# A change to a kernel

A Trainium2 kernel in raw Bass. Each change is traced through the code before it is run; then its result is given, and at the end why.

## The inputs

The reference program's inputs, by name, type and shape:

~~~text
x: float32 [2, 256, 128]
ctx_1024: float32 [2, 512, 128]
L0_xattn_Wq: float32 [128, 128]
L0_xattn_bq: float32 [128]
L0_xattn_Wk: float32 [128, 128]
L0_xattn_bk: float32 [128]
L0_xattn_Wv: float32 [128, 128]
L0_xattn_bv: float32 [128]
L0_xattn_Wo: float32 [128, 128]
L0_xattn_bo: float32 [128]
L0_ffn_w_red: float32 [128, 16]
L0_ffn_wg: float32 [8, 16]
L0_ffn_w1: float32 [8, 128, 512]
L0_ffn_b1: float32 [8, 512]
L0_ffn_w2: float32 [8, 512, 128]
L0_ffn_b2: float32 [8, 128]
L1_xattn_wq: float32 [128, 128]
L1_xattn_wk: float32 [64, 128]
L1_xattn_wv: float32 [64, 128]
L1_xattn_wo: float32 [128, 128]
L1_xattn_ln_gamma: float32 [128]
L1_xattn_ln_beta: float32 [128]
L1_ffn_router_W: float32 [128, 15]
L1_ffn_router_b: float32 [15]
L1_ffn_sW1: float32 [128, 128]
L1_ffn_sb1: float32 [128]
L1_ffn_sW2: float32 [128, 128]
L1_ffn_sb2: float32 [128]
L1_ffn_eW1: float32 [15, 128, 128]
L1_ffn_eb1: float32 [15, 128]
L1_ffn_eW2: float32 [15, 128, 128]
L1_ffn_eb2: float32 [15, 128]
~~~

## The kernel

This version passes the check below. Parts that the changes do not touch are left out, as marked.

~~~python
from contextlib import ExitStack
import numpy as np
import concourse.bass as bass
from concourse import mybir
F32 = mybir.dt.float32
BF16 = mybir.dt.bfloat16
U32 = mybir.dt.uint32
ALU = mybir.AluOpType
ACT = mybir.ActivationFunctionType
AX = mybir.AxisListType.X
P = 128
D = 128
B = 2
R = 2
NQ = R * P
NK = 512
KT = NK // P
H = 16
DH = D // H
NG = H // 4
E0, F0, GD = 8, 512, 16
FC = F0 // P
E1 = 15
TOP = 3
QSCALE = float(1.0 / np.sqrt(DH))
LN_EPS = 1e-5
MAGIC = 1.5 * 2.0 ** 23
TWO_ONES = float(np.array([0x3F803F80], np.uint32).view(np.float32)[0])
LOWEST = -3.0e38
MARK = 3.0e38
K_PART = (0, 1, 2, 0, 1, 0)
Q_PART = (0, 0, 0, 1, 1, 2)
K_RUNS = ((0, 3, 0, True), (3, 2, 0, True), (5, 1, 0, True))
Q_RUNS = ((0, 3, 0, False), (3, 2, 1, False), (5, 1, 2, False))
SHIFT_ROW = 8 * len(K_PART)
def value_head(layer, s):
    a, p = divmod(s, 8)
    return 2 * p + a if layer == 0 else 2 * (p // 2) + a
def key_group(layer, s):
    return s % 8 if layer == 0 else (s % 8) // 2
def build_schedule():
    steps = []
    def attention(layer, first, last, extra):
        g0, g1 = 8 * layer, 8 * layer + 8
        for g in range(first, last):
            for i in range(4):
                if i == 1 and g0 <= g + 1 < g1:
                    steps.append(("max_rows", g + 1))
                if g0 <= g + 2 < g1:
# ... lines 50 to 86 left out
    })
    def experts0(b, extra):
        for e in range(-1, E0):
            for q in range(2):
                if e + 1 < E0:
                    steps.append(("hidden0", b, e + 1, q))
                if e >= 0:
                    steps.append(("output0", b, e, q))
                steps.extend(extra.get((e, q), []))
# ... lines 96 to 133 left out
    })
    def experts1(b, extra):
        for e in range(-2, E1 + 1):
            if e + 2 <= E1:
                steps.append(("hidden1", b, e + 2))
            if e >= 0:
                steps.append(("output1", b, e, 0))
                steps.append(("output1", b, e, 1))
            steps.extend(extra.get(e, []))
        steps.append(("store", b))
# ... lines 144 to 154 left out
    experts1(1, {})
    return steps
SCHEDULE = build_schedule()
X_FILLS = {
# ... lines 159 to 165 left out
X_COUNT = {}
# ... lines 167 to 171 left out
ORDER = {}
for _s in SCHEDULE:
    ORDER.setdefault(_s[0], []).append(_s)
def nth(*step):
    return ORDER[step[0]].index(step) + 1
def transformer(nc, x, ctx, Wq, bq, Wk, bk, Wv, bv, Wo, bo, w_red, wg, w1, b1, w2, b2, wq1, wk1, wv1, wo1,
                gamma, beta, rW, rb, sW1, sb1, sW2, sb2, eW1, eb1, eW2, eb2, out):
    with ExitStack() as stack:
        def sb(name, shape, dt=F32):
            return stack.enter_context(nc.sbuf_tensor(name, shape, dt))
        def sem(name):
            return stack.enter_context(nc.semaphore(name))
# ... lines 184 to 199 left out
        hn = sb("hn", [P, B, R, D])
        hT = sb("hT", [P, B, NQ])
        att = sb("att", [P, B, R, D])
        attT = sb("attT", [P, B, NQ])
        acc = sb("acc", [P, B, R, D])
        bst = sb("bst", [P, R, 6])
        mv = sb("mv", [P, R, 2])
# ... lines 207 to 236 left out
        K = [sb("K0", [P, B, 8, NK], BF16), sb("K1", [P, B, 4, NK], BF16)]
        Q = [sb(f"Q{n}", [P, B, H, NQ], BF16) for n in range(2)]
        V = [sb("V0", [P, B, KT, H, 32]), sb("V1", [P, B, KT, 8, 32])]
# ... lines 240 to 243 left out
        rsum = sb("rsum", [P, R, H])
        hid = prob[:, :, 0, :, :]
        hid1 = prob[:, 0, 0, :, :]
        w1s = sb("w1s", [P, E0, F0])
        w2s = sb("w2s", [P, E0, FC, D])
        b1r = sb("b1r", [E0 * FC, P])
        b1T = sb("b1T", [P, E0 * FC])
# ... lines 251 to 260 left out
        top0 = sb("top0", [P, R, 8])
        oh0 = sb("oh0", [P, B, R, E0])
        ntop0 = sb("ntop0", [P, B, R])
        lgk0 = sb("lgk0", [P, B, R, E0])
        ge0 = sb("ge0", [P, B, R, E0])
        gsum0 = sb("gsum0", [P, B, R])
        score0 = sb("score0", [P, B, R])
        ohT = sb("ohT", [E0, NQ])
        place = K[0][:, :, :, :].rearrange("p b g k -> p (b g k)").bitcast(F32)
        e1w, e2w = (place[:, n * (E1 + 1) * D:(n + 1) * (E1 + 1) * D].rearrange("p (e d) -> p e d", d=D) for n in range(2))
        e1r = sb("e1r", [E1 + 1, D])
        e1T = sb("e1T", [P, E1 + 1])
        e2r = sb("e2r", [E1 + 1, D])
        rWs = sb("rWs", [P, E1])
        lg1 = sb("lg1", [P, R, E1 + 5])
        rep1 = sb("rep1", [P, R, 8])
        mr1 = sb("mr1", [P, R, E1 + 5])
        top1 = sb("top1", [P, R, 8])
        sel1 = sb("sel1", [P, R, E1])
        ntop1 = sb("ntop1", [P, R])
        ge1 = sb("ge1", [P, R, E1])
        gsum1 = sb("gsum1", [P, R])
        rsum1 = sb("rsum1", [P, R])
        cw = sb("cw", [P, B, R, E1 + 1])
        cwT = sb("cwT", [E1 + 1, NQ])
        k_dram = [[nc.dram_tensor(f"k_dram{n}{b}", [6, 2, 64 // (n + 1), NK], BF16, kind="Internal").ap() for b in range(B)]
                  for n in range(2)]
        q_dram = [[nc.dram_tensor(f"q_dram{n}{b}", [6, 2, 64, NQ], BF16, kind="Internal").ap() for b in range(B)]
                  for n in range(2)]
        SA = [stack.enter_context(nc.psum_tensor(f"SA{n}", [P, 512], F32)) for n in range(2)]
        SB = [stack.enter_context(nc.psum_tensor(f"SB{n}", [P, 512], F32)) for n in range(2)]
        OB = stack.enter_context(nc.psum_tensor("OB", [P, 512], F32))
        MB = stack.enter_context(nc.psum_tensor("MB", [P, 512], F32))
        X = [stack.enter_context(nc.psum_tensor(f"X{n}", [P, 512], F32)) for n in range(2)]
        YB = [OB, MB]
        HB = [SB[0], SB[1], SA[0], SA[1]]
        in_x, in_ctx, in_w0, in_bias0 = [sem("in_x0"), sem("in_x1")], [sem("in_ctx0"), sem("in_ctx1")], sem("in_w0"), sem("in_bias0")
        in_bo, in_gb, in_w1n = sem("in_bo"), sem("in_gb"), sem("in_w1n")
        in_route, in_f0, in_f1 = sem("in_route"), sem("in_f0"), sem("in_f1")
        s_ident, s_const, s_pfill, s_vfill = sem("s_ident"), sem("s_const"), sem("s_pfill"), sem("s_vfill")
        x_full = [sem("x0_full"), sem("x1_full")]
        x_read = [sem("x0_read"), sem("x1_read")]
        s_sa_full, s_sa_max = sem("s_sa_full"), sem("s_sa_max")
        s_mb_full, s_mb_read, s_shift = sem("s_mb_full"), sem("s_mb_read"), sem("s_shift")
        s_sb_full, s_exp = sem("s_sb_full"), sem("s_exp")
        s_ob_full, s_ob_read = sem("s_ob_full"), sem("s_ob_read")
        s_kp, s_qp = sem("s_kp"), sem("s_qp")
        s_kwr = [[sem(f"s_kwr{n}{b}") for b in range(B)] for n in range(2)]
        s_qwr = [[sem(f"s_qwr{n}{b}") for b in range(B)] for n in range(2)]
        s_kst = [[sem(f"s_kst{n}{b}") for b in range(B)] for n in range(2)]
        s_qst = [[sem(f"s_qst{n}{b}") for b in range(B)] for n in range(2)]
        s_stats, s_rstd, s_norm, s_sq, s_rms, s_quant = (sem("s_stats"), sem("s_rstd"), sem("s_norm"), sem("s_sq"),
                                                         sem("s_rms"), sem("s_quant"))
        s_xres, s_bqs = sem("s_xres"), sem("s_bqs")
        s_csq, s_cstat, s_cq = sem("s_csq"), sem("s_cstat"), sem("s_cq")
        s_wabs, s_walpha, s_wtern = sem("s_wabs"), sem("s_walpha"), sem("s_wtern")
        s_wgsq, s_wgnorm, s_wgn = sem("s_wgsq"), sem("s_wgnorm"), sem("s_wgn")
        s_pick, s_gate, s_cw = sem("s_pick"), sem("s_gate"), sem("s_cw")
        s_h0_full, s_h0, s_y0_full, s_y0 = sem("s_h0_full"), sem("s_h0"), sem("s_y0_full"), sem("s_y0")
        s_h1_full, s_h1, s_y1_full, s_y1 = sem("s_h1_full"), sem("s_h1"), sem("s_y1_full"), sem("s_y1")
        s_end0 = sem("s_end0")
        s_stored = sem("s_stored")
        s_v, s_p = sem("s_v"), sem("s_p")
        GQ = 8 * 2
        stage_in = {"q0": xin, "f0": x1, "q1": x2, "o1": att, "f1": x3}
        def fill_view(t):
            return t.rearrange("p g k -> p (g k)").bitcast(F32)
        def xread(bank, *step):
            return x_read[bank], X_COUNT[bank, step]
        def split_group(g):
            return g // 8, g % 8 // NG, g % NG
        block = stack.enter_context(nc.Block())
        @block.sync
        def _(sp):
            sp.dma_start(xin[:, 0, :, :], x[0].rearrange("(r p) d -> p r d", p=P)).then_inc(in_x[0], 16)
            for b in range(B):
                sp.dma_start(cx[:, b * KT:(b + 1) * KT, :], ctx[b].rearrange("(k p) d -> p k d", p=P)).then_inc(in_ctx[b], 16)
                if b == 0:
                    sp.dma_start(xin[:, 1, :, :], x[1].rearrange("(r p) d -> p r d", p=P)).then_inc(in_x[1], 16)
            def stack_rows(parts, runs, dram, dst, written, done):
                rows, _, cols = parts.shape
                for j, m, part, rising in runs:
                    src = parts[:, part:part + m, :] if rising else parts[:, part:part + 1, :].broadcast_to([rows, m, cols])
                    sp.dma_start(dram[j:j + m].rearrange("m a r c -> (a r) m c"), src).then_inc(written, 16)
                sp.wait_ge(written, 16 * len(runs))
                for a in range(2):
                    sp.dma_start(dst(a)[64 * a:64 * a + SHIFT_ROW].rearrange("r s c -> r (s c)"),
                                 dram[:, a].rearrange("j (d s) c -> j d (s c)", d=DH)).then_inc(done, 16)
            for step in SCHEDULE:
                kind = step[0]
                if kind == "kproj":
                    _, n, b = step
                    sp.wait_ge(s_kp, nth(*step))
                    if (n, b) == (0, 0):
                        sp.wait_ge(s_const, 1)
                    else:
                        sp.wait_ge(s_pfill, 2 if n == 0 else 5)
                    stack_rows(kp[0:P // (n + 1), :, :], K_RUNS, k_dram[n][b], lambda a: K[n][:, b, :, :], s_kwr[n][b], s_kst[n][b])
                elif kind == "qproj":
                    _, n, b = step
                    sp.wait_ge(s_qp, nth(*step))
                    if (n, b) == (0, 0):
                        sp.wait_ge(s_const, 4)
                    else:
                        sp.wait_ge(s_pfill, 3 if n == 0 else 6)
                    stack_rows(qp[:, :, :], Q_RUNS, q_dram[n][b], lambda a: Q[n][:, b, 8 * a:8 * a + 8, :], s_qwr[n][b], s_qst[n][b])
                elif kind == "max_rows":
                    n, b, g = split_group(step[1])
                    row = 64 * (g // 2) + SHIFT_ROW
                    sp.wait_ge(s_mb_read, step[1] + 1)
                    sp.wait_ge(s_sa_full, 8 * (step[1] + 1))
                    sp.dma_start(Q[n][row:row + 1, b, 4 * g:4 * g + 4, :], nm[:, step[1] % 2, :]).then_inc(s_shift, 16)
                elif step == ("hidden0", 0, 0, 0):
                    sp.wait_ge(s_sb_full, 8 * 8)
                    sp.dma_start(e1w[:, 0:E1, :], eW1.rearrange("e d h -> d e h")).then_inc(in_f1, 16)
                    sp.dma_start(e1w[:, E1, :], sW1).then_inc(in_f1, 16)
                    sp.dma_start(e2w[:, 0:E1, :], eW2.rearrange("e h d -> h e d")).then_inc(in_f1, 16)
                    sp.dma_start(e2w[:, E1, :], sW2).then_inc(in_f1, 16)
                elif kind == "store":
                    b = step[1]
                    sp.wait_ge(s_y1, (b + 1) * (E1 + 1) * R)
                    sp.dma_start(out[b].rearrange("(r p) d -> p r d", p=P), acc[:, b, :, :]).then_inc(s_stored, 16)
            sp.wait_ge(s_stored, 16 * B)
        @block.gpsimd
        def _(pool):
            count = [0]
            def then(ins):
                count[0] += 1
                ins.then_inc(s_p, 1)
                pool.wait_ge(s_p, count[0])
# ... lines 391 to 395 left out
            pool.wait_ge(s_vfill, 2)
            pool.dma_start(bias3[:, 0:1], bq.rearrange("(p a d) -> a d p", p=8, a=2), allow_slow_non_contiguous=True).then_inc(in_bias0, 16)
            pool.dma_start(bias3[:, 1:2], bk.rearrange("(p a d) -> a d p", p=8, a=2), allow_slow_non_contiguous=True).then_inc(in_bias0, 16)
            pool.dma_start(bias3[:, 2:3], bv.rearrange("(p o) -> p o", o=1)).then_inc(in_bias0, 16)
            pool.dma_start(bo_b[:, :], bo.rearrange("(o d) -> o d", o=1).broadcast_to([P, D])).then_inc(in_bo, 16)
            for step in SCHEDULE:
                kind = step[0]
                if kind == "stats":
# ... lines 404 to 406 left out
                    pool.tensor_tensor(rstd[:, :], vareps[:, :], expo[:, 0:R], ALU.pow).then_inc(s_rstd, 1)
                elif kind == "norm" and step[1] in ("q1", "o1"):
                    pool.wait_ge(s_sq, NORMQ.index(step) + 1)
                    then(pool.tensor_scalar(ms[:, :], sumsq[:, :], 1.0 / D, 1e-6, ALU.mult, ALU.add))
                    pool.tensor_tensor(rms[:, :], ms[:, :], expo[:, 0:R], ALU.pow).then_inc(s_rms, 1)
                elif kind == "kproj" and step == ("kproj", 0, 0):
                    pool.memset(V[0][:, 0].rearrange("p k h c -> p (k h c)"), 1.0).then_inc(s_pfill, 1)
                    pool.memset(fill_view(K[0][:, 1]), TWO_ONES).then_inc(s_pfill, 1)
# ... lines 415 to 456 left out
        def _(act):
            for n, w in enumerate((Wk, Wq, Wv, Wo)):
                act.dma_start(w0n[:, n, :], w).then_inc(in_w0, 16)
            for step in SCHEDULE:
# ... lines 461 to 485 left out
                elif kind == "bias_turn":
# ... lines 487 to 489 left out
                    for h in range(2):
                        e = slice(h * E0 // 2, (h + 1) * E0 // 2)
                        act.dma_start(w1s[:, e, :], w1[e].rearrange("e d f -> d e f")).then_inc(in_f0, 16)
                        act.dma_start(w2s[:, e, :, :].rearrange("p e c d -> p (e c) d"),
                                      w2[e].rearrange("e (c f) d -> f (e c) d", c=FC)).then_inc(in_f0, 16)
                elif kind == "kproj":
                    _, n, b = step
                    act.wait_ge(x_full[0], X_COUNT[0, step])
                    if n == 0 and b == 0:
                        act.wait_ge(in_bias0, 48)
                    if nth(*step) > 1:
                        act.wait_ge(s_kp, nth(*step) - 1)
                    rows = P // (n + 1)
                    if n == 0:
                        act.activation(kf[:, :], X[0][:, :], ACT.Identity, bias=bias3[:, 1:2]).then_inc(x_read[0], 1)
                    else:
                        act.activation(kf[0:rows, :], X[0][0:rows, :], ACT.Copy).then_inc(x_read[0], 1)
                elif kind == "qproj":
# ... lines 508 to 511 left out
                    if n == 0:
                        act.wait_ge(s_bqs, 1)
                        act.activation(qf[:, :], X[1][:, 0:NQ], ACT.Identity, bias=bqs[:, :], scale=QSCALE).then_inc(x_read[1], 1)
                    else:
                        act.activation(qf[:, :], X[1][:, 0:NQ], ACT.Copy, scale=QSCALE).then_inc(x_read[1], 1)
# ... lines 517 to 524 left out
                elif kind == "max_rows":
                    g = step[1]
                    act.wait_ge(s_mb_full, g + 1)
                    if g >= 2:
                        act.wait_ge(s_shift, 16 * (g - 1))
                    act.activation(nm[:, g % 2, :], MB[0:4, 0:NQ], ACT.Copy).then_inc(s_mb_read, 1)
                elif kind == "exp":
                    _, g, i = step
                    if i == 0 and g >= 2:
                        act.wait_ge(s_ob_full, g - 1)
                    if i == 0 and g in (8, 9):
                        act.wait_ge(s_y0_full, B * E0 * R)
                    for u in range(2):
                        n = 8 * g + 2 * i + u
                        act.wait_ge(s_sb_full, n + 1)
                        act.activation(prob[:, g % 2, i, 2 * u:2 * u + 2, :].rearrange("p k q -> p (k q)"), SB[u][:, :],
                                       ACT.Exp).then_inc(s_exp, 1)
                elif kind == "values" and step[2] == KT - 1:
                    g = step[1]
                    act.wait_ge(s_ob_full, g + 1)
                    if g % NG == 0 and g:
                        n, b, _ = split_group(g - 1)
                        act.wait_ge(x_full[1], X_COUNT[1, ("out_turn", n, b)])
                    act.activation(oT[:, g % NG, :], OB[:, 0:NQ], ACT.Copy).then_inc(s_ob_read, 1)
                elif kind == "gate_exp0":
                    b = step[1]
                    act.wait_ge(s_gate, LOGITS0[b])
                    for r in range(R):
                        act.activation(ge0[:, b, r, :], lgk0[:, b, r, :], ACT.Exp, bias=ntop0[:, b, r:r + 1],
                                       accum_out=gsum0[:, b, r:r + 1]).then_inc(s_pick, 1)
                elif kind == "logits1":
                    b = step[1]
                    act.wait_ge(s_gate, LOGITS1[b])
                    for r in range(R):
                        act.activation(ge1[:, r, :], lg1[:, r, 0:E1], ACT.Exp, bias=ntop1[:, r:r + 1],
                                       accum_out=gsum1[:, r:r + 1]).then_inc(s_pick, 1)
                elif kind == "hidden0":
                    _, b, e, q = step
                    if b == 0 and e < 2 and q == 0:
                        act.wait_ge(s_ob_full, 8)
                    if (b, e, q) == (0, 0, 0):
                        act.wait_ge(*xread(0, "bias_turn"))
                    n = b * E0 + e
                    if n >= 2:
                        act.wait_ge(s_y0_full, R * (n - 1))
                    act.wait_ge(s_h0_full, 2 * n + q + 1)
                    for c in range(2 * q, 2 * q + 2):
                        last = act.activation(hid[:, n % 2, c, :], SB[q][:, (c % 2) * NQ:(c % 2 + 1) * NQ], ACT.Gelu,
                                              bias=b1T[:, e * FC + c:e * FC + c + 1])
                    last.then_inc(s_h0, 1)
                elif kind == "hidden1":
                    _, b, e = step
                    n = b * (E1 + 1) + e
                    if n == 0:
                        act.wait_ge(s_ob_full, GQ)
                    if n >= 4:
                        act.wait_ge(s_y1_full, R * (n - 3))
                    act.wait_ge(s_h1_full, n + 1)
                    act.activation(hid1[:, n % 4, :], HB[n % 4][:, 0:NQ], ACT.Relu, bias=e1T[:, e:e + 1]).then_inc(s_h1, 1)
        @block.vector
        def _(dve):
            count = [0]
            def then(ins):
                count[0] += 1
                ins.then_inc(s_v, 1)
                dve.wait_ge(s_v, count[0])
            def split(full, rest, parts, done):
                then(dve.tensor_copy(parts[:, 0, :], full))
                then(dve.tensor_tensor(rest, full, parts[:, 0, :], ALU.subtract))
                then(dve.tensor_copy(parts[:, 1, :], rest))
                dve.tensor_tensor(parts[:, 2, :], rest, parts[:, 1, :], ALU.subtract).then_inc(done, 1)
            dve.memset(fill_view(K[0][:, 0]), TWO_ONES).then_inc(s_const, 1)
            dve.memset(ones[:, :], 1.0).then_inc(s_const, 1)
            then(dve.memset(halves[:, :], 0.0))
            for a in range(2):
                last = dve.memset(halves[64 * a:64 * a + 64, 64 * a:64 * a + 64], 1.0)
            last.then_inc(s_const, 1)
            dve.memset(fill_view(Q[0][:, 0]), 0.0).then_inc(s_const, 1)
            dve.wait_ge(s_ident, 1)
            dve.tensor_scalar(negident[:, :], ident[:, :], -1.0, None, ALU.mult).then_inc(s_ident, 1)
            for t in (lg0, lg1, rep0, rep1):
                last = dve.memset(t[:, :, :], LOWEST)
            last.then_inc(s_const, 1)
            dve.memset(cw[:, :, :, E1:E1 + 1], 1.0).then_inc(s_const, 1)
            for step in SCHEDULE:
                kind = step[0]
                if kind == "w0_turn":
                    dve.wait_ge(x_full[1], X_COUNT[1, step])
# ... lines 613 to 635 left out
                elif kind == "norm":
# ... lines 637 to 657 left out
                    last.then_inc(s_sq, 1)
                    then(dve.tensor_reduce(amax[:, :], hn[:, b, :, :], AX, ALU.max, apply_absolute_value=True))
                elif kind == "quant":
                    _, stage, b = step
# ... lines 662 to 673 left out
                elif kind == "turn":
                    _, stage, b = step
                    dve.wait_ge(x_full[0], X_COUNT[0, step])
                    dve.tensor_copy(hT[:, b, :], X[0][:, 0:NQ]).then_inc(x_read[0], 1)
                elif kind == "kproj":
                    _, n, b = step
# ... lines 680 to 692 left out
                elif kind == "scores":
                    _, g, i = step
                    for r in range(R):
                        n = 8 * g + 2 * i + r
                        if i == 0 and g >= 2:
                            dve.wait_ge(s_mb_full, g - 1)
                        dve.wait_ge(s_sa_full, n + 1)
                        dve.tensor_reduce(mx[:, g % 2, r, i:i + 1], SA[r][:, :], AX, ALU.max).then_inc(s_sa_max, 1)
                elif kind == "bias_turn":
                    dve.wait_ge(x_full[0], X_COUNT[0, step])
                    dve.tensor_copy(b1T[:, :], X[0][:, 0:E0 * FC])
                    dve.tensor_copy(e1T[:, :], X[0][:, 64:64 + E1 + 1]).then_inc(x_read[0], 1)
                    dve.wait_ge(in_route, 16 * 9)
                    dve.tensor_tensor_reduce(wgsq[:, :], wgn[:, :], wgn[:, :], 1.0, 0.0, ALU.mult, ALU.add,
                                             wgs[:, 0:1]).then_inc(s_wgsq, 1)
                elif kind == "ctx_measure":
                    dve.wait_ge(s_csq, 1)
                    dve.tensor_reduce(cstat[:, 0, :], csq[:, :, :], AX, ALU.add)
                    dve.tensor_reduce(cstat[:, 1, :], cx[:, :, :], AX, ALU.max, apply_absolute_value=True).then_inc(s_csq, 1)
                elif kind == "ctx_quant":
                    dve.wait_ge(s_csq, 2)
# ... lines 714 to 723 left out
                elif kind == "w1_measure":
                    dve.wait_ge(in_w1n, 64)
                    dve.tensor_reduce(wsum[:, :], w1n[:, :, :], AX, ALU.add, apply_absolute_value=True).then_inc(s_wabs, 1)
                    dve.wait_ge(x_full[1], X_COUNT[1, step])
                    for n, size in enumerate((D * D, D * D // 2, D * D)):
# ... lines 729 to 781 left out
                elif kind == "logits0":
                    b = step[1]
                    dve.wait_ge(s_const, 6)
                    dve.wait_ge(x_full[1], X_COUNT[1, step])
                    logits = X[1][:, 0:R * E0].rearrange("p (r e) -> p r e", r=R)
                    dve.tensor_copy(lgk0[:, b, :, :], logits)
                    dve.tensor_copy(lg0[:, :, 0:E0], logits).then_inc(x_read[1], 1)
                    dve.wait_ge(*xread(1, *step))
                    for r in range(R):
                        last = dve.max(top0[:, r, :], lg0[:, r, :])
                    then(last)
                    dve.tensor_scalar(ntop0[:, b, :], top0[:, :, 0], -1.0, None, ALU.mult).then_inc(s_gate, 1)
                    then(dve.tensor_copy(rep0[:, :, 0:1], top0[:, :, 0:1]))
                    for r in range(R):
                        last = dve.match_replace(mr0[:, r, :], rep0[:, r, :], lg0[:, r, :], MARK)
                    then(last)
                    dve.tensor_tensor(oh0[:, b, :, :], mr0[:, :, 0:E0], lg0[:, :, 0:E0], ALU.not_equal).then_inc(s_cw, 1)
                elif kind == "pick0":
                    b = step[1]
                    dve.wait_ge(x_full[0], X_COUNT[0, step])
                    dve.tensor_copy(ohT[:, :], X[0][0:E0, 0:NQ]).then_inc(x_read[0], 1)
                    dve.wait_ge(x_full[1], X_COUNT[1, step])
                    dve.tensor_copy(acc[:, b].rearrange("p r d -> p (r d)"), X[1][:, 0:NQ]).then_inc(x_read[1], 1)
                elif kind == "output0":
                    _, b, e, r = step
                    n = R * (b * E0 + e) + r
                    dve.wait_ge(s_y0_full, n + 1)
                    if e == 0:
                        dve.wait_ge(*xread(1, "pick0", b))
                    else:
                        dve.wait_ge(s_y0, n - 1)
                    dve.scalar_tensor_tensor(acc[:, b, r, :], YB[r][:, 0:D], oh0[:, b, r, e:e + 1], acc[:, b, r, :],
                                             ALU.mult, ALU.add).then_inc(s_y0, 1)
                elif kind == "end0":
                    b = step[1]
                    dve.wait_ge(s_pick, GATE_EXP0[b] + R)
                    dve.wait_ge(s_y0, (b + 1) * E0 * R)
                    then(dve.reciprocal(score0[:, b, :], gsum0[:, b, :]))
                    for r in range(R):
                        last = dve.scalar_tensor_tensor(x2[:, b, r, :], acc[:, b, r, :], score0[:, b, r:r + 1],
                                                        x1[:, b, r, :], ALU.mult, ALU.add)
                    last.then_inc(s_end0, 1)
                elif kind == "logits1":
                    b = step[1]
                    dve.wait_ge(x_full[1], X_COUNT[1, step])
                    dve.tensor_tensor(lg1[:, :, 0:E1], X[1][:, 0:R * E1].rearrange("p (r e) -> p r e", r=R),
                                      rb_b[:, :].unsqueeze(1).broadcast_to([P, R, E1]), ALU.add).then_inc(x_read[1], 1)
                    dve.wait_ge(*xread(1, *step))
                    for r in range(R):
                        last = dve.max(top1[:, r, :], lg1[:, r, :])
                    then(last)
                    dve.tensor_scalar(ntop1[:, :], top1[:, :, 0], -1.0, None, ALU.mult).then_inc(s_gate, 1)
                    then(dve.tensor_copy(rep1[:, :, 0:TOP], top1[:, :, 0:TOP]))
                    for r in range(R):
                        last = dve.match_replace(mr1[:, r, :], rep1[:, r, :], lg1[:, r, :], MARK)
                    then(last)
                    then(dve.tensor_tensor(sel1[:, :, :], mr1[:, :, 0:E1], lg1[:, :, 0:E1], ALU.not_equal))
                elif kind == "pick1":
                    b = step[1]
                    dve.wait_ge(s_pick, EXP1[b])
                    then(dve.reciprocal(rsum1[:, :], gsum1[:, :]))
                    for r in range(R):
                        last = dve.scalar_tensor_tensor(cw[:, b, r, 0:E1], ge1[:, r, :], rsum1[:, r:r + 1], sel1[:, r, :],
                                                        ALU.mult, ALU.mult)
                    last.then_inc(s_cw, 1)
                    dve.wait_ge(x_full[0], X_COUNT[0, step])
                    dve.tensor_copy(cwT[:, :], X[0][0:E1 + 1, 0:NQ]).then_inc(x_read[0], 1)
                    dve.wait_ge(x_full[1], X_COUNT[1, step])
                    dve.tensor_tensor(acc[:, b].rearrange("p r d -> p (r d)"), X[1][:, 0:NQ],
                                      x3[:, b].rearrange("p r d -> p (r d)"), ALU.add).then_inc(x_read[1], 1)
                elif kind == "output1":
                    _, b, e, r = step
                    n = R * (b * (E1 + 1) + e) + r
                    dve.wait_ge(s_y1_full, n + 1)
                    if e == 0:
                        dve.wait_ge(*xread(1, "pick1", b))
                    else:
                        dve.wait_ge(s_y1, n - 1)
                    dve.scalar_tensor_tensor(acc[:, b, r, :], YB[r][:, 0:D], cw[:, b, r, e:e + 1], acc[:, b, r, :],
                                             ALU.mult, ALU.add).then_inc(s_y1, 1)
        @block.tensor
        def _(pe):
            pe.wait_ge(s_ident, 2)
            pe.wait_ge(s_const, 3)
            def fill(bank, step):
                n = X_COUNT[bank, step]
                if n > 1:
                    pe.wait_ge(x_read[bank], n - 1)
            for step in SCHEDULE:
                kind = step[0]
                if kind == "ctx_turn" or kind == "ctxq_turn":
                    c = step[1]
                    src = cx if kind == "ctx_turn" else csq
                    fill(c, step)
                    if kind == "ctx_turn":
                        pe.wait_ge(in_ctx[c], 16)
                    else:
                        pe.wait_ge(s_cq, 1)
                    for k in range(KT):
                        last = pe.transpose(X[c][:, k * P:(k + 1) * P], src[:, c * KT + k, :], ident[:, :])
                    last.then_inc(x_full[c], 1)
                elif kind == "w0_turn":
                    fill(1, step)
                    pe.wait_ge(in_w0, 64)
                    for n in range(4):
                        last = pe.transpose(X[1][:, n * D:(n + 1) * D], w0n[:, n, :], ident[:, :])
                    last.then_inc(x_full[1], 1)
                elif kind == "w1_measure":
                    fill(1, step)
                    pe.wait_ge(s_wabs, 1)
                    for n in range(3):
                        last = pe.matmul(X[1][:, n:n + 1], (halves if n == 1 else ones)[:, :], wsum[:, n:n + 1],
                                         start=True, stop=True)
                    last.then_inc(x_full[1], 1)
                elif kind == "w1_turn":
# ... lines 897 to 917 left out
                elif kind == "kproj":
# ... lines 919 to 923 left out
                    pe.matmul(X[0][0:rows, :], wT[n][:, 0, 0:rows], ctxT[:, b * NK:(b + 1) * NK],
                              start=True, stop=True).then_inc(x_full[0], 1)
                elif kind == "vproj":
                    _, n, b = step
# ... lines 928 to 930 left out
                    for k in range(KT):
                        last = pe.matmul(X[1][:, k * w:(k + 1) * w], ctxT[:, b * NK + k * P:b * NK + (k + 1) * P],
                                         wT[n][:, 2, 0:w], start=True, stop=True)
                    last.then_inc(x_full[1], 1)
                elif kind == "qproj":
                    _, n, b = step
                    fill(1, step)
                    pe.wait_ge(*xread(0, "turn", ("q0", "q1")[n], b))
                    pe.matmul(X[1][:, 0:NQ], wT[n][:, 1, :], hT[:, b, :], start=True, stop=True).then_inc(x_full[1], 1)
                elif kind == "scores":
                    _, gg, i = step
                    n, b, g = split_group(gg)
                    if i == 0 and g == 0:
                        pe.wait_ge(s_kst[n][b], 16 * 2)
                        pe.wait_ge(s_qst[n][b], 16 * 2)
                    s = 4 * g + i
                    for r in range(R):
                        u = 8 * gg + 2 * i + r
                        if u >= 2:
                            pe.wait_ge(s_sa_max, u - 1)
                        pe.matmul(SA[r][:, :], Q[n][:, b, s, r * P:(r + 1) * P], K[n][:, b, key_group(n, s), :],
                                  start=True, stop=True).then_inc(s_sa_full, 1)
                elif kind == "max_rows":
                    g = step[1]
                    pe.wait_ge(s_sa_max, 8 * (g + 1))
                    if g:
                        pe.wait_ge(s_mb_read, g)
                    if g == 8:
                        pe.wait_ge(s_y0, B * E0 * R)
                    for r in range(R):
                        last = pe.matmul(MB[0:4, r * P:(r + 1) * P], mx[:, g % 2, r, :], negident[:, :], start=True, stop=True)
                    last.then_inc(s_mb_full, 1)
                elif kind == "exp":
# ... lines 964 to 966 left out
                    if i == 0:
                        pe.wait_ge(s_shift, 16 * (gg + 1))
                    if gg == 8 and i == 0:
                        pe.wait_ge(s_h0, 2 * B * E0)
                    for u in range(2):
# ... lines 972 to 974 left out
                        for k in range(2):
                            kt = 2 * u + k
                            last = pe.matmul(SB[u][:, k * NQ:(k + 1) * NQ],
                                             K[n][:, b, key_group(n, s), kt * P:(kt + 1) * P], Q[n][:, b, s, :],
                                             start=True, stop=True)
                        last.then_inc(s_sb_full, 1)
                elif kind == "values":
                    _, gg, kt = step
                    n, b, g = split_group(gg)
                    if kt == 0:
# ... lines 985 to 988 left out
                        if gg == 8:
                            pe.wait_ge(s_y0, B * E0 * R)
                    for j in range(4):
                        last = pe.matmul(OB[32 * j:32 * j + 32, 0:NQ], V[n][:, b, kt, value_head(n, 4 * g + j), :],
                                         prob[:, gg % 2, j, kt, :], start=(kt == 0), stop=(kt == KT - 1))
                    if kt == KT - 1:
# ... lines 995 to 1013 left out
                elif kind == "out_proj":
# ... lines 1015 to 1017 left out
                    for r in range(R):
                        last = pe.matmul(X[1][:, r * D:(r + 1) * D], attT[:, b, r * P:(r + 1) * P], wT[n][:, 3, :],
                                         start=True, stop=True)
                    last.then_inc(x_full[1], 1)
                elif kind == "red0":
                    b = step[1]
                    fill(0, step)
                    pe.wait_ge(*xread(0, "turn", "f0", b))
                    pe.matmul(X[0][0:GD, 0:NQ], wreds[:, :], hT[:, b, :], start=True, stop=True).then_inc(x_full[0], 1)
                elif kind == "logits0":
                    b = step[1]
                    fill(1, step)
                    pe.wait_ge(*xread(0, "red0", b))
                    for r in range(R):
                        last = pe.matmul(X[1][:, r * E0:(r + 1) * E0], redT[:, r * P:(r + 1) * P], wgT[:, :], start=True, stop=True)
                    last.then_inc(x_full[1], 1)
                elif kind == "pick0":
                    b = step[1]
                    fill(0, step)
                    pe.wait_ge(s_cw, CW_AT["logits0", b])
                    for r in range(R):
                        last = pe.transpose(X[0][0:E0, r * P:(r + 1) * P], oh0[:, b, r, :], ident[:, :])
                    last.then_inc(x_full[0], 1)
                    fill(1, step)
                    pe.wait_ge(*xread(0, *step))
                    for r in range(R):
                        last = pe.matmul(X[1][:, r * D:(r + 1) * D], ohT[:, r * P:(r + 1) * P], b2r[:, :], start=True, stop=True)
                    last.then_inc(x_full[1], 1)
                elif kind == "hidden0":
                    _, b, e, q = step
                    n = b * E0 + e
                    if n == 0 and q == 0:
                        pe.wait_ge(s_exp, 64)
                        pe.wait_ge(in_f0, 64)
                    if n >= 1:
                        pe.wait_ge(s_h0, 2 * n + q - 1)
                    for c in range(2 * q, 2 * q + 2):
                        last = pe.matmul(SB[q][:, (c % 2) * NQ:(c % 2 + 1) * NQ], w1s[:, e, c * P:(c + 1) * P], hT[:, b, :],
                                         start=True, stop=True)
                    last.then_inc(s_h0_full, 1)
                elif kind == "output0":
                    _, b, e, r = step
                    n = b * E0 + e
                    pe.wait_ge(s_h0, 2 * n + 2)
                    if n == 0 and r == 0:
                        pe.wait_ge(s_ob_read, 8)
                        pe.wait_ge(s_mb_read, 8)
                    if n >= 1:
                        pe.wait_ge(s_y0, R * n + r - 1)
                    for c in range(FC):
                        last = pe.matmul(YB[r][:, 0:D], hid[:, n % 2, c, r * P:(r + 1) * P], w2s[:, e, c, :],
                                         start=(c == 0), stop=(c == FC - 1))
                    last.then_inc(s_y0_full, 1)
                elif kind == "logits1":
                    b = step[1]
                    fill(1, step)
                    pe.wait_ge(*xread(0, "turn", "f1", b))
                    for r in range(R):
                        last = pe.matmul(X[1][:, r * E1:(r + 1) * E1], hT[:, b, r * P:(r + 1) * P], rWs[:, :], start=True, stop=True)
                    last.then_inc(x_full[1], 1)
                elif kind == "pick1":
                    b = step[1]
                    fill(0, step)
                    pe.wait_ge(s_cw, CW_AT["pick1", b])
                    for r in range(R):
                        last = pe.transpose(X[0][0:E1 + 1, r * P:(r + 1) * P], cw[:, b, r, :], ident[:, :])
                    last.then_inc(x_full[0], 1)
                    fill(1, step)
                    pe.wait_ge(*xread(0, *step))
                    for r in range(R):
                        last = pe.matmul(X[1][:, r * D:(r + 1) * D], cwT[:, r * P:(r + 1) * P], e2r[:, :], start=True, stop=True)
                    last.then_inc(x_full[1], 1)
                elif kind == "hidden1":
                    _, b, e = step
                    n = b * (E1 + 1) + e
                    if n == 0:
                        pe.wait_ge(s_exp, 128)
                        pe.wait_ge(in_f1, 64)
                    if n == 2:
                        pe.wait_ge(s_sa_max, 8 * GQ)
                    if n >= 4:
                        pe.wait_ge(s_h1, n - 3)
                    pe.matmul(HB[n % 4][:, 0:NQ], e1w[:, e, :], hT[:, b, :], start=True, stop=True).then_inc(s_h1_full, 1)
                elif kind == "output1":
                    _, b, e, r = step
                    n = b * (E1 + 1) + e
                    pe.wait_ge(s_h1, n + 1)
                    if n == 0 and r == 0:
                        pe.wait_ge(s_ob_read, GQ)
                        pe.wait_ge(s_mb_read, GQ)
                    if n >= 1:
                        pe.wait_ge(s_y1, R * n + r - 1)
                    pe.matmul(YB[r][:, 0:D], hid1[:, n % 4, r * P:(r + 1) * P], e2w[:, e, :],
                              start=True, stop=True).then_inc(s_y1_full, 1)
def _counts():
    gate, pick, cws = 0, 0, 0
    logits0, logits1, gexp0, exp1, cw_at = {}, {}, {}, {}, {}
    norm, normq = [], []
    for s in SCHEDULE:
        if s[0] == "norm":
            (norm if s[1] in ("q0", "f0", "f1") else normq).append(s)
        if s[0] in ("logits0", "logits1"):
            gate += 1
            (logits0 if s[0] == "logits0" else logits1)[s[1]] = gate
        if s[0] == "gate_exp0":
            gexp0[s[1]] = pick
            pick += R
        if s[0] == "logits1":
            pick += R
            exp1[s[1]] = pick
        if s[0] in ("logits0", "pick1"):
            cws += 1
            cw_at[s[0], s[1]] = cws
    return logits0, logits1, gexp0, exp1, cw_at, norm, normq
LOGITS0, LOGITS1, GATE_EXP0, EXP1, CW_AT, NORM, NORMQ = _counts()
_INS = ["x", "ctx_1024", "L0_xattn_Wq", "L0_xattn_bq", "L0_xattn_Wk", "L0_xattn_bk", "L0_xattn_Wv", "L0_xattn_bv",
        "L0_xattn_Wo", "L0_xattn_bo", "L0_ffn_w_red", "L0_ffn_wg", "L0_ffn_w1", "L0_ffn_b1", "L0_ffn_w2", "L0_ffn_b2",
        "L1_xattn_wq", "L1_xattn_wk", "L1_xattn_wv", "L1_xattn_wo", "L1_xattn_ln_gamma", "L1_xattn_ln_beta",
        "L1_ffn_router_W", "L1_ffn_router_b", "L1_ffn_sW1", "L1_ffn_sb1", "L1_ffn_sW2", "L1_ffn_sb2",
        "L1_ffn_eW1", "L1_ffn_eb1", "L1_ffn_eW2", "L1_ffn_eb2"]
def kernel(**inputs):
    import concourse.bacc as _bacc
# ... lines 1140 to 1142 left out
    for name in _INS:
        a = np.ascontiguousarray(inputs[name])
        arrays[f"in_{name}_dram"] = a
        args.append(nc.dram_tensor(f"in_{name}_dram", a.shape, mybir.dt.from_np(a.dtype), kind="ExternalInput").ap())
    args.append(nc.dram_tensor("out_0_dram", (B, NQ, D), F32, kind="ExternalOutput").ap())
    transformer(nc, *args)
    r = _run(nc, [arrays], core_ids=[0])
    return r.results[0]["out_0_dram"]
~~~

## The check

Each version is built for the chip and then run in the instruction-level simulator with its race detector on. The run must end, and the outputs must be finite and agree with the reference within bounds. A version can fail by a data race, a semaphore race, a deadlock, NaN or inf, wrong values, a read of memory that it has not written, or a refusal by the build. The simulator fills memory that was never written with NaN and refuses most reads of bytes that still belong to an earlier tile.

## Change 1, to the kernel above

~~~diff
--- before.py
+++ after.py
@@ -327,6 +327,8 @@
             return t.rearrange("p g k -> p (g k)").bitcast(F32)
         def xread(bank, *step):
             return x_read[bank], X_COUNT[bank, step]
+        def y_place(n, r):
+            return YB[r][:, (n % 4) * D:(n % 4 + 1) * D]
         def split_group(g):
             return g // 8, g % 8 // NG, g % NG
         block = stack.enter_context(nc.Block())
@@ -810,7 +812,7 @@
                         dve.wait_ge(*xread(1, "pick0", b))
                     else:
                         dve.wait_ge(s_y0, n - 1)
-                    dve.scalar_tensor_tensor(acc[:, b, r, :], YB[r][:, 0:D], oh0[:, b, r, e:e + 1], acc[:, b, r, :],
+                    dve.scalar_tensor_tensor(acc[:, b, r, :], y_place(n // R, r), oh0[:, b, r, e:e + 1], acc[:, b, r, :],
                                              ALU.mult, ALU.add).then_inc(s_y0, 1)
                 elif kind == "end0":
                     b = step[1]
@@ -857,7 +859,7 @@
                         dve.wait_ge(*xread(1, "pick1", b))
                     else:
                         dve.wait_ge(s_y1, n - 1)
-                    dve.scalar_tensor_tensor(acc[:, b, r, :], YB[r][:, 0:D], cw[:, b, r, e:e + 1], acc[:, b, r, :],
+                    dve.scalar_tensor_tensor(acc[:, b, r, :], y_place(n // R, r), cw[:, b, r, e:e + 1], acc[:, b, r, :],
                                              ALU.mult, ALU.add).then_inc(s_y1, 1)
         @block.tensor
         def _(pe):
@@ -1062,10 +1064,10 @@
                     if n == 0 and r == 0:
                         pe.wait_ge(s_ob_read, 8)
                         pe.wait_ge(s_mb_read, 8)
-                    if n >= 1:
-                        pe.wait_ge(s_y0, R * n + r - 1)
+                    if n >= 4:
+                        pe.wait_ge(s_y0, R * (n - 4) + r + 1)
                     for c in range(FC):
-                        last = pe.matmul(YB[r][:, 0:D], hid[:, n % 2, c, r * P:(r + 1) * P], w2s[:, e, c, :],
+                        last = pe.matmul(y_place(n, r), hid[:, n % 2, c, r * P:(r + 1) * P], w2s[:, e, c, :],
                                          start=(c == 0), stop=(c == FC - 1))
                     last.then_inc(s_y0_full, 1)
                 elif kind == "logits1":
@@ -1105,9 +1107,9 @@
                     if n == 0 and r == 0:
                         pe.wait_ge(s_ob_read, GQ)
                         pe.wait_ge(s_mb_read, GQ)
-                    if n >= 1:
-                        pe.wait_ge(s_y1, R * n + r - 1)
-                    pe.matmul(YB[r][:, 0:D], hid1[:, n % 4, r * P:(r + 1) * P], e2w[:, e, :],
+                    if n >= 4:
+                        pe.wait_ge(s_y1, R * (n - 4) + r + 1)
+                    pe.matmul(y_place(n, r), hid1[:, n % 4, r * P:(r + 1) * P], e2w[:, e, :],
                               start=True, stop=True).then_inc(s_y1_full, 1)
 def _counts():
     gate, pick, cws = 0, 0, 0
~~~

### Trace

1. The hunks, in order.
- New helper `y_place(n, r)`: columns `(n % 4) * D` to `(n % 4 + 1) * D` of `YB[r]`, where `YB = [OB, MB]`.
- DVE `output0`: the PSUM operand becomes `y_place(n // R, r)`; its waits stay.
- DVE `output1`: the same, with `cw` as the scalar.
- PE `output0`: the wait `s_y0 >= R*n + r - 1` from n >= 1 becomes `s_y0 >= R*(n-4) + r + 1` from n >= 4; the output is `y_place(n, r)`.
- PE `output1`: the same change on `s_y1`.

2. Bounds and bank. OB and MB are `[P, 512]` F32, 2048 bytes per partition, one bank each. With D = 128 the four places are columns 0-127, 128-255, 256-383 and 384-511, byte offsets 0, 512, 1024 and 1536. The last ends at 2048, so nothing leaves the bank. Each matmul output is 128 fp32 wide. All four places of one r share a bank and all 128 partitions.

3. Do both engines name the same place? On DVE, `n = R * (b * E0 + e) + r`, so `n // R = b * E0 + e`, which is PE's n. For b=0, e=1, r=1: DVE n=3, 3//2=1, columns 128-255; PE n=1, the same columns. For `output1` with b=1, e=15, r=1: DVE n=63, 63//2=31, 31%4=3; PE n=31, also place 3. The addressing agrees, and `s_y0_full`/`s_y1_full >= n + 1` still puts the matching matmul before its read.

4. Can a place be overwritten before it is read? PE at n=4, r=0 waits `s_y0 >= 1`, the increment of DVE (0, r=0). At n=4, r=1 it waits for 2. At n=15, r=1 it waits for 2*11+2=24, the read of n=11, r=1, which used place 3 as well. For `output1`, n=31, r=1 waits for 56, the read of n=27, r=1. Only DVE increments these semaphores and its order is fixed. At the level of bytes, the reuse is closed by `pe.wait_ge(s_y0, R * (n - 4) + r + 1)` and its twin.

5. Does `start=True` damage an unread place? The Trainium skill's PSUM page states that the first matmul clears the written bits of the whole bank over the written quadrants, but not the data. In `output0` the group has FC = 4 matmuls, c=0 to 3, issued back to back into one place; the next group in that bank begins only after `stop`. No two groups are open at once in one bank. Finished sums keep their data, and no later matmul accumulates onto them. This suspicion closes with the loop `for c in range(FC)`.

6. Is a write to one place allowed while DVE reads another in the same bank? The Trainium skill's PSUM page says that a TensorE write and a VectorE read on one bank and 32-partition quadrant at once collide, even with disjoint columns, and that the guard must be by bank and quadrant. So the question is whether anything orders the DVE read of place k before the PE write of place k+1.

7. The old wait gave exactly that. At n, r it asked for `R*n + r - 1 = R*(n-1) + r + 1`, the read of the immediately preceding output in the same bank. For n=1, r=0 that is 1. The new code has no DVE wait at n=1, 2 or 3, and afterwards asks for a read four places back.

8. Could another chain supply the order? Layer 0 has `extra` steps between experts whose schedule is partly left out, so some pairs there might be ordered by an `x_read` wait. The final call is printed as `experts1(1, {})`, with no extras, so that stretch is decisive. Its steps are `hidden1(1, e+2)`, `output1(1, e, 0)`, `output1(1, e, 1)`.

Take b=1, e=0: n=16, place 0. PE writes OB columns 0-127 and raises `s_y1_full` to 33. DVE then reads OB columns 0-127 and raises `s_y1` to 33.

PE continues with `output1(1,0,1)` on MB, which waits `s_h1 >= 17` and `s_y1 >= 26`. Then `hidden1(1,3)` has n=19 and waits `s_h1 >= 16`. Then `output1(1,1,0)` has n=17: it waits `s_h1 >= 18` and `s_y1 >= 2*13+0+1 = 27`, and writes OB columns 128-255.

9. Does `s_h1 >= 18` lead back to DVE's increment 33? ACT's hidden activation for n=17 waits `s_y1_full >= R*(17-3) = 28` and `s_h1_full >= 18`. Both are PE increments, from matmuls rather than DVE reads. Thus 27 is the highest `s_y1` value guaranteed, against the needed 33. The DVE read of OB for n=16 and the PE write of OB for n=17 have no order. The same holds for MB at r=1: wait 28, needed 34. At the end, n=31, r=0 waits for 55 while the preceding OB read is increment 61.

10. The rest of the removed wait. `hid` is double buffered by ACT's `s_y0_full >= R*(n-1)`, untouched. `hid1` has four slots guarded by `s_y1_full >= R*(n-3)`, untouched. `end0` waits `s_y0 >= (b+1)*E0*R`, and layer 1's first uses of OB and MB wait `s_y0, B * E0 * R`; both still cover every read. The store waits for all of that batch's `s_y1` counts. The accumulator chain on DVE keeps `s_y0`/`s_y1 >= n - 1`, so the read of `acc[:, b, r, :]` follows its write two instructions earlier.

11. Deadlock? The new PE waits ask for less than before, and every other wait is unchanged, so no new cycle arises. Operand legality is unchanged too: DVE reads one PSUM tensor, PE writes fp32 to PSUM.

12. Weighing. Byte addresses, counts and has_written use are sound, so values would come out right if nothing overlapped. What is missing is the ordering per bank: PE may write the next place of OB or MB while DVE reads the previous one, on all 128 partitions. Layer 0 at n=1 is the earliest candidate, and the extras-free `experts1(1, {})` shows it without any unseen line. The forecast is a PSUM bank conflict reported as a data race.

Verdict before the run: it fails with a data race (chance of passing: 7 in 100).

### Result

The version failed with a data race.

~~~text
PsumBankConflict: PSUM bank conflict (core 0): PE WRITE(MB) and the earlier DVE READ(MB) both use PSUM bank 5, partitions 0-31, and nothing orders them: the earlier instruction is DVE instruction #179 and engine PE is only synchronized with DVE instructions through #178.
Prior Instruction I-1301 : DVE TensorScalarPtr wait:S[x1_read]>=15 out=[dt.float32@acc_set+128:[[512, 128], [1, 128]]] in=[dt.float32@MB_set:[[512, 128], [1, 128]], dt.float32@oh0_set+8:[[32, 128], [1, 1]], dt.float32@acc_set+128:[[512, 128], [1, 128]]] op0=AluOpType.mult reverse0=False op1=AluOpType.add reverse1=False apply_transpose=False is_tensor_scalar_addr=False is_scalar_tensor_tensor=True is_tensor_tensor_scan=False negate_second_output=False  update:S[s_y0]++1
Current Instruction I-2728 :  PE Matmult wait:S[s_h0]>=4 out=[dt.float32@MB_set+128:[[512, 128], [1, 128]]] in=[dt.float32@w2s_set+512:[[4096, 128], [1, 128]], dt.float32@prob_set+4224:[[8192, 128], [1, 128]]] start_tensor_calc=True stop_tensor_calc=False tile_size=(128, 128) tile_position=(0, 0) 
~~~

## Why change 1 failed

Another version passed the same check. Against the failing version:

~~~diff
--- before.py
+++ after.py
@@ -293,7 +293,7 @@
         MB = stack.enter_context(nc.psum_tensor("MB", [P, 512], F32))
         X = [stack.enter_context(nc.psum_tensor(f"X{n}", [P, 512], F32)) for n in range(2)]
         YB = [OB, MB]
-        HB = [SB[0], SB[1], SA[0], SA[1]]
+        Y1 = [OB, MB, SA[0], SA[1]]
         in_x, in_ctx, in_w0, in_bias0 = [sem("in_x0"), sem("in_x1")], [sem("in_ctx0"), sem("in_ctx1")], sem("in_w0"), sem("in_bias0")
         in_bo, in_gb, in_w1n = sem("in_bo"), sem("in_gb"), sem("in_w1n")
         in_route, in_f0, in_f1 = sem("in_route"), sem("in_f0"), sem("in_f1")
@@ -327,8 +327,6 @@
             return t.rearrange("p g k -> p (g k)").bitcast(F32)
         def xread(bank, *step):
             return x_read[bank], X_COUNT[bank, step]
-        def y_place(n, r):
-            return YB[r][:, (n % 4) * D:(n % 4 + 1) * D]
         def split_group(g):
             return g // 8, g % 8 // NG, g % NG
         block = stack.enter_context(nc.Block())
@@ -582,7 +580,7 @@
                     if n >= 4:
                         act.wait_ge(s_y1_full, R * (n - 3))
                     act.wait_ge(s_h1_full, n + 1)
-                    act.activation(hid1[:, n % 4, :], HB[n % 4][:, 0:NQ], ACT.Relu, bias=e1T[:, e:e + 1]).then_inc(s_h1, 1)
+                    act.activation(hid1[:, n % 4, :], SB[n % 2][:, 0:NQ], ACT.Relu, bias=e1T[:, e:e + 1]).then_inc(s_h1, 1)
         @block.vector
         def _(dve):
             count = [0]
@@ -812,7 +810,7 @@
                         dve.wait_ge(*xread(1, "pick0", b))
                     else:
                         dve.wait_ge(s_y0, n - 1)
-                    dve.scalar_tensor_tensor(acc[:, b, r, :], y_place(n // R, r), oh0[:, b, r, e:e + 1], acc[:, b, r, :],
+                    dve.scalar_tensor_tensor(acc[:, b, r, :], YB[r][:, 0:D], oh0[:, b, r, e:e + 1], acc[:, b, r, :],
                                              ALU.mult, ALU.add).then_inc(s_y0, 1)
                 elif kind == "end0":
                     b = step[1]
@@ -854,12 +852,12 @@
                 elif kind == "output1":
                     _, b, e, r = step
                     n = R * (b * (E1 + 1) + e) + r
-                    dve.wait_ge(s_y1_full, n + 1)
+                    dve.wait_ge(s_y1_full, n - r + R)
                     if e == 0:
                         dve.wait_ge(*xread(1, "pick1", b))
                     else:
                         dve.wait_ge(s_y1, n - 1)
-                    dve.scalar_tensor_tensor(acc[:, b, r, :], y_place(n // R, r), cw[:, b, r, e:e + 1], acc[:, b, r, :],
+                    dve.scalar_tensor_tensor(acc[:, b, r, :], Y1[n // R % 4][:, r * D:(r + 1) * D], cw[:, b, r, e:e + 1], acc[:, b, r, :],
                                              ALU.mult, ALU.add).then_inc(s_y1, 1)
         @block.tensor
         def _(pe):
@@ -1064,10 +1062,10 @@
                     if n == 0 and r == 0:
                         pe.wait_ge(s_ob_read, 8)
                         pe.wait_ge(s_mb_read, 8)
-                    if n >= 4:
-                        pe.wait_ge(s_y0, R * (n - 4) + r + 1)
+                    if n >= 1:
+                        pe.wait_ge(s_y0, R * n + r - 1)
                     for c in range(FC):
-                        last = pe.matmul(y_place(n, r), hid[:, n % 2, c, r * P:(r + 1) * P], w2s[:, e, c, :],
+                        last = pe.matmul(YB[r][:, 0:D], hid[:, n % 2, c, r * P:(r + 1) * P], w2s[:, e, c, :],
                                          start=(c == 0), stop=(c == FC - 1))
                     last.then_inc(s_y0_full, 1)
                 elif kind == "logits1":
@@ -1095,11 +1093,9 @@
                     if n == 0:
                         pe.wait_ge(s_exp, 128)
                         pe.wait_ge(in_f1, 64)
-                    if n == 2:
-                        pe.wait_ge(s_sa_max, 8 * GQ)
-                    if n >= 4:
-                        pe.wait_ge(s_h1, n - 3)
-                    pe.matmul(HB[n % 4][:, 0:NQ], e1w[:, e, :], hT[:, b, :], start=True, stop=True).then_inc(s_h1_full, 1)
+                    if n >= 2:
+                        pe.wait_ge(s_h1, n - 1)
+                    pe.matmul(SB[n % 2][:, 0:NQ], e1w[:, e, :], hT[:, b, :], start=True, stop=True).then_inc(s_h1_full, 1)
                 elif kind == "output1":
                     _, b, e, r = step
                     n = b * (E1 + 1) + e
@@ -1107,9 +1103,11 @@
                     if n == 0 and r == 0:
                         pe.wait_ge(s_ob_read, GQ)
                         pe.wait_ge(s_mb_read, GQ)
-                    if n >= 4:
-                        pe.wait_ge(s_y1, R * (n - 4) + r + 1)
-                    pe.matmul(y_place(n, r), hid1[:, n % 4, r * P:(r + 1) * P], e2w[:, e, :],
+                    if n == 2 and r == 0:
+                        pe.wait_ge(s_sa_max, 8 * GQ)
+                    if n >= 4 and r == 0:
+                        pe.wait_ge(s_y1, R * (n - 3))
+                    pe.matmul(Y1[n % 4][:, r * D:(r + 1) * D], hid1[:, n % 4, r * P:(r + 1) * P], e2w[:, e, :],
                               start=True, stop=True).then_inc(s_y1_full, 1)
 def _counts():
     gate, pick, cws = 0, 0, 0
~~~

The message pairs the PE write at `MB_set+128` with the DVE read at `MB_set`. The operands `oh0_set+8` and `acc_set+128` identify the read as `output0` with b=0, e=0, r=1. The PE wait `S[s_h0]>=4` is `2 * n + 2` at n=1, so the write is r=1, place 1.

Both lie in bank 5. The kernel above had `pe.wait_ge(s_y0, R * n + r - 1)`, which here is `s_y0 >= 2`, the increment of exactly that read. The change waits only from n >= 4, and `s_h0` is raised by ACT, which does not wait for that read. Separate columns do not help: the message's rule, and the Trainium skill's PSUM page, go by bank and partitions.

The repair restores the old wait and `YB[r][:, 0:D]` in layer 0. In layer 1, `Y1[n % 4]` puts both r of one expert in one bank. `dve.wait_ge(s_y1_full, n - r + R)` holds DVE until both writes are finished, and `pe.wait_ge(s_y1, R * (n - 3))` holds PE until both reads of four experts back are done. Moving the hidden outputs to `SB[n % 2]` frees SA, guarded by `s_sa_max`. This cures the fault.

A chip could be harmed too (not run): the skill's page reports `PSUM_COLLISION` and mostly wrong data for overlapping accesses of this kind.

The trace in hindsight. The forecast was right. Steps 6 and 7 decided it: the rule goes by bank, and the removed wait was the preceding read's own increment. Step 12's "Layer 0 at n=1" is where the check stopped, at r=1, so the doubt in step 8 about unprinted extras is settled for that pair.

The numbers 24, 26, 27, 28, 33, 34, 55 and 61 recount correctly. Step 9's "27 is the highest `s_y1` value guaranteed" is unproven, because PE's waits in `pick1` may imply more and their place in the schedule is left out. They precede the DVE read that raises `s_y1` to 33, so the layer 1 finding stands, though not run. The passing version does not have that second instance.

To carry over. When a change spreads successive outputs over columns of one PSUM bank and relaxes the writer's wait, check that each TensorE write is still ordered after the VectorE read of the previous output in that bank and those partitions, or that read is held until the write is finished; order after the read of the same columns alone is not enough.
